# Split-precision float32r products for one half of the third MLP layer's contraction in the final dense stage

A Trainium2 kernel in raw Bass, reviewed for correctness before it was run.

## The reference

~~~python
import numpy as np
import jax
import jax.numpy as jnp
def _softmax(x, axis=-1):
    return jax.nn.softmax(x, axis=axis)
def _gelu(x):
    return jax.nn.gelu(x, approximate=True)
def _silu(x):
    return jax.nn.silu(x)
def _sigmoid(x):
    return jax.nn.sigmoid(x)
def _layernorm(x, axis=-1, eps=1e-05):
    m = jnp.mean(x, axis=axis, keepdims=True)
    v = jnp.var(x, axis=axis, keepdims=True)
    return (x - m) / jnp.sqrt(v + eps)
def _scatter_add(tgt, idx, src, axis=0):
    return tgt.at[idx].add(src)
def _segment_sum(src, seg, n):
    return jax.ops.segment_sum(src, seg, n)
kernel_name = 'mk_gnn_preln_d2_gnn_r64_d87d3c'
def setup_inputs(seed: int=0):
    np.random.seed(seed)
    _w = jnp.asarray
    def _rec_inputs():
        import jax
        import jax.numpy as jnp
        _gk = jax.random.key(seed)
        x = -0.0003713 + 1 * jax.random.normal(jax.random.fold_in(_gk, 1), (100000, 128), jnp.float32)
        src = jax.random.randint(jax.random.fold_in(_gk, 2), (25000,), 0, 100000, jnp.int32)
        dst = jnp.minimum((100000 * jax.random.uniform(jax.random.fold_in(_gk, 3), (25000,)) ** 2.0).astype(jnp.int32), 99999)
        _o = jnp.argsort(dst, stable=True)
        src = src[_o]
        dst = dst[_o]
        edge_attr_64 = 0.000189758 + 1.00013 * jax.random.normal(jax.random.fold_in(_gk, 13), (25000, 64), jnp.float32)
        return (x, src, dst, edge_attr_64)
    x, src, dst, edge_attr_64 = _rec_inputs()
    def _L0_gnn_setup():
        import jax, jax.numpy as jnp
        import numpy as np
        N_NODES = 100000
        N_EDGES = 12500
        F_IN = 128
        def _seg_mean(vals, idx, deg, n):
            s = jax.ops.segment_sum(vals, idx, num_segments=n)
            return s / jnp.maximum(deg, 1.0)[:, None]
        key = jax.random.key(seed)
        ks = jax.random.split(key, 8)
        feat = jax.random.normal(ks[0], (N_NODES, F_IN), dtype=jnp.float32)
        src = jax.random.randint(ks[1], (N_EDGES,), 0, N_NODES, dtype=jnp.int32)
        dst = jax.random.randint(ks[2], (N_EDGES,), 0, N_NODES, dtype=jnp.int32)
        scale1 = 1.0 / np.sqrt(3 * F_IN)
        W1 = jax.random.normal(ks[3], (3 * F_IN, F_IN), dtype=jnp.float32) * scale1
        b1 = jax.random.normal(ks[4], (F_IN,), dtype=jnp.float32) * scale1
        W2 = jax.random.normal(ks[5], (3 * F_IN, F_IN), dtype=jnp.float32) * scale1
        b2 = jax.random.normal(ks[6], (F_IN,), dtype=jnp.float32) * scale1
        return {'feat': feat, 'src': src, 'dst': dst, 'W1': W1, 'b1': b1, 'W2': W2, 'b2': b2}
    _L0_gnn_all = _L0_gnn_setup()
    _L0_gnn_in = {k: v for k, v in _L0_gnn_all.items() if k in ('W1', 'b1', 'W2', 'b2')}
    del _L0_gnn_all
    def _L1_gnn_setup():
        import jax, jax.numpy as jnp
        import numpy as np
        N_NODES = 50000
        N_EDGES = 12500
        N_GRAPHS = 64
        NEG_SLOPE = 0.01
        def leaky_relu(x):
            return jnp.where(x >= 0, x, NEG_SLOPE * x)
        key = jax.random.key(seed)
        ks = jax.random.split(key, 10)
        x = jax.random.normal(ks[0], (N_NODES, 128), dtype=jnp.float32)
        edge_index = jax.random.randint(ks[1], (2, N_EDGES), 0, N_NODES, dtype=jnp.int64)
        edge_attr = jax.random.normal(ks[2], (N_EDGES, 64), dtype=jnp.float32)
        u = jax.random.normal(ks[3], (N_GRAPHS, 64), dtype=jnp.float32)
        batch = jnp.sort(jax.random.randint(ks[4], (N_NODES,), 0, N_GRAPHS, dtype=jnp.int64))
        s1 = 1.0 / np.sqrt(256)
        w1 = jax.random.uniform(ks[5], (256, 256), jnp.float32, -s1, s1)
        b1 = jnp.zeros((256,), jnp.float32)
        w2 = jax.random.uniform(ks[6], (256, 256), jnp.float32, -s1, s1)
        b2 = jnp.zeros((256,), jnp.float32)
        w3 = jax.random.uniform(ks[7], (256, 128), jnp.float32, -s1, s1)
        b3 = jnp.zeros((128,), jnp.float32)
        return {'x': x, 'edge_index': edge_index, 'edge_attr': edge_attr, 'u': u, 'batch': batch, 'w1': w1, 'b1': b1, 'w2': w2, 'b2': b2, 'w3': w3, 'b3': b3}
    _L1_gnn_all = _L1_gnn_setup()
    _L1_gnn_in = {k: v for k, v in _L1_gnn_all.items() if k in ('u', 'w1', 'b1', 'w2', 'b2', 'w3', 'b3')}
    del _L1_gnn_all
    return {'x': x, 'src': src, 'dst': dst, 'edge_attr_64': edge_attr_64, 'L0_gnn_W1': _L0_gnn_in['W1'], 'L0_gnn_b1': _L0_gnn_in['b1'], 'L0_gnn_W2': _L0_gnn_in['W2'], 'L0_gnn_b2': _L0_gnn_in['b2'], 'L1_gnn_u': _L1_gnn_in['u'], 'L1_gnn_w1': _L1_gnn_in['w1'], 'L1_gnn_b1': _L1_gnn_in['b1'], 'L1_gnn_w2': _L1_gnn_in['w2'], 'L1_gnn_b2': _L1_gnn_in['b2'], 'L1_gnn_w3': _L1_gnn_in['w3'], 'L1_gnn_b3': _L1_gnn_in['b3']}
def reference(x, src, dst, edge_attr_64, L0_gnn_W1, L0_gnn_b1, L0_gnn_W2, L0_gnn_b2, L1_gnn_u, L1_gnn_w1, L1_gnn_b1, L1_gnn_w2, L1_gnn_b2, L1_gnn_w3, L1_gnn_b3):
    import jax
    import jax.numpy as jnp
    def _L0_gnn_ref(feat, src, dst, W1, b1, W2, b2):
        import jax, jax.numpy as jnp
        import numpy as np
        N_NODES = 100000
        N_EDGES = 12500
        F_IN = 128
        def _seg_mean(vals, idx, deg, n):
            s = jax.ops.segment_sum(vals, idx, num_segments=n)
            return s / jnp.maximum(deg, 1.0)[:, None]
        n = feat.shape[0]
        ones = jnp.ones((src.shape[0],), dtype=feat.dtype)
        deg_in = jax.ops.segment_sum(ones, dst, num_segments=n)
        deg_out = jax.ops.segment_sum(ones, src, num_segments=n)
        def layer(h, W, b, act):
            fwd_neigh = _seg_mean(h[src], dst, deg_in, n)
            bwd_neigh = _seg_mean(h[dst], src, deg_out, n)
            out = jnp.concatenate([h, fwd_neigh, bwd_neigh], axis=1) @ W + b
            return act(out)
        h = layer(feat, W1, b1, jax.nn.relu)
        h = layer(h, W2, b2, lambda x: x)
        return h
    def _L1_gnn_ref(x, edge_index, edge_attr, u, batch, w1, b1, w2, b2, w3, b3):
        import jax, jax.numpy as jnp
        import numpy as np
        N_NODES = 50000
        N_EDGES = 12500
        N_GRAPHS = 64
        NEG_SLOPE = 0.01
        def leaky_relu(x):
            return jnp.where(x >= 0, x, NEG_SLOPE * x)
        col = edge_index[1]
        agg = jax.ops.segment_sum(edge_attr, col, num_segments=x.shape[0])
        h = jnp.concatenate([x, agg, u[batch]], axis=1)
        h = leaky_relu(h @ w1 + b1)
        h = leaky_relu(h @ w2 + b2)
        return h @ w3 + b3
    edge_index = jnp.stack([src, dst])
    batch0 = jnp.zeros((100000,), jnp.int32)
    h = jnp.maximum(_layernorm(x, axis=-1), 0.0)
    x = x + _L0_gnn_ref(h, src, dst, L0_gnn_W1, L0_gnn_b1, L0_gnn_W2, L0_gnn_b2)
    h = jnp.maximum(_layernorm(x, axis=-1), 0.0)
    x = x + _L1_gnn_ref(h, edge_index, edge_attr_64, L1_gnn_u, batch0, L1_gnn_w1, L1_gnn_b1, L1_gnn_w2, L1_gnn_b2, L1_gnn_w3, L1_gnn_b3)
    return x
_drawn_inputs = setup_inputs
def setup_inputs(seed=0):
    import zlib
    import numpy as np
    out = dict(_drawn_inputs(seed))
    spreads = {'L1_gnn_b1': (0.0, 0.564), 'L1_gnn_b2': (0.0, 0.1), 'L1_gnn_b3': (0.0, 0.1)}
    factors = {'edge_attr_64': 2.998}
    for name, (base, spread) in spreads.items():
        noise = np.random.default_rng([zlib.crc32(name.encode()), seed]).standard_normal(out[name].shape)
        drawn = base * np.exp(spread * noise) if base else spread * noise
        out[name] = jnp.asarray(drawn.astype(out[name].dtype))
    for name, factor in factors.items():
        out[name] = (out[name] * factor).astype(out[name].dtype)
    return out
~~~

## The kernel before

This version passed the check below.

Parts that the change does not touch are left out, as marked.

~~~python
from contextlib import ExitStack
import concourse.bass as bass
from concourse import mybir
ALU = mybir.AluOpType
ACT = mybir.ActivationFunctionType
F32 = mybir.dt.float32
F32R = mybir.dt.float32r
BF16 = mybir.dt.bfloat16
F16 = mybir.dt.float16
I32 = mybir.dt.int32
P = 128
EPS = 1e-5
SLOPE = 0.01
def gnn_kernel(nc, x, src, dst, edge_attr, W1, b1, W2, b2, u, w1, b1m, w2, b2m, w3, b3, out):
    N, F = x.shape
    E, FA = edge_attr.shape
    H = w1.shape[1]
    HB = H // P
    ROW = F + FA
    T = 4
    BLK = T * P
    EG = 2 * P
    G = (E + EG - 1) // EG
    GS = 2 * EG
    STEPS = 2 * G
    assert F == P and 2 * FA == P and (STEPS - 1) * BLK < N <= STEPS * BLK and STEPS % 4 == 0
    TAIL = E - (G - 1) * EG
    HI = STEPS * T
    NK = HI * P
    assert N + EG <= NK
    DUMP = NK
    NR = NK + GS
    HALF = HI // 2
    assert (NR - N) % 8 == 0 and (NR - N) // 8 <= P and NR % (4 * P) == 0
    CH = 7
    CW = HI // CH
    assert CW * CH == HI and CW <= P and HALF <= 512
    pre1 = nc.dram_tensor("pre1", (NR, F), F32, kind="Internal").ap()
    node1 = nc.dram_tensor("node1", (NR, ROW), F32, kind="Internal").ap()
    msg1 = nc.dram_tensor("msg1", (G, P, 4, F), F32, kind="Internal").ap()
    msg2 = nc.dram_tensor("msg2", (G, P, 2, F), F32, kind="Internal").ap()
    keyrow = nc.dram_tensor("keyrow", (G, GS), F32, kind="Internal").ap()
    recip_in = nc.dram_tensor("recip_in", (NK, 1), F32, kind="Internal").ap()
    recip_out = nc.dram_tensor("recip_out", (NK, 1), F32, kind="Internal").ap()
    with ExitStack() as ctx:
        def sb(name, shape, dt=F32):
            return ctx.enter_context(nc.sbuf_tensor(name, shape, dt))
        def during(stage):
            return lambda name, shape, dt=F32: stage.enter_context(nc.sbuf_tensor(name, shape, dt))
        def sem(name):
            return ctx.enter_context(nc.semaphore(name))
        bank = [ctx.enter_context(nc.psum_tensor(f"bank{i}", [P, 512], F32)) for i in range(8)]
        ident = sb("ident", [P, P])
        later = sb("later", [P, GS])
        dumpcol = sb("dumpcol", [P, 4])
        W1s = sb("W1s", [P, 3, F])
        W2s = sb("W2s", [P, 3, F])
        b1col = sb("b1col", [P, 1])
        b2s = sb("b2s", [P, F])
        w1x = sb("w1x", [P, H])
        w1a = sb("w1a", [P, H])
        w1u = sb("w1u", [FA, H])
        u0 = sb("u0", [FA, 1])
        w2s = sb("w2s", [P, HB, H])
        w1x_hi, w1x_lo = sb("w1x_hi", [P, H], F32R), sb("w1x_lo", [P, H], F32R)
        w1a_hi, w1a_lo = sb("w1a_hi", [P, H], F32R), sb("w1a_lo", [P, H], F32R)
        w2_hi, w2_lo = sb("w2_hi", [P, HB, H], F32R), sb("w2_lo", [P, HB, H], F32R)
        w3s = sb("w3s", [P, HB, F])
        b3s = sb("b3s", [P, F])
        bias1 = sb("bias1", [P, HB])
        bias2 = sb("bias2", [P, HB])
        bias1_small = sb("bias1_small", [P, HB])
        bias2_small = sb("bias2_small", [P, HB])
        keys = sb("keys", [P, 2, 4, G])
        repkey = sb("repkey", [P, 4, G])
        recip = sb("recip", [P, 4, G])
        recip_buf = sb("recip_buf", [P, 4, 2])
        eps = sb("eps", [P, 1])
        rows = sb("rows", [P, 4, 6, F])
        resid = sb("resid", [P, 4, T, F])
        normed = sb("normed", [P, 4, 6, F])
        stats = sb("stats", [P, 4, 6, 6])
        moments = sb("moments", [P, 4, 6, 2])
        spread = sb("spread", [P, 4, 6])
        rstd = sb("rstd", [P, 4, 6])
        index = sb("index", [P, 4, 4], I32)
        hT = sb("hT", [P, 4, 6, P])
# ... lines 88 to 107 left out
            own = during(stage)
            group_msg = own("group_msg", [P, 2, 4, ROW])
            keyall = own("keyall", [P, 2, GS])
            same = own("same", [P, 2, 4, GS])
            masked = own("masked", [P, 4, GS])
            repeats = own("repeats", [P, 2, 4])
            todump = own("todump", [P, 2, 4])
            rep_index = own("rep_index", [P, 2, 4], I32)
            summed = own("summed", [P, 2, 4, ROW])
        with ExitStack() as stage:
            own = during(stage)
            h_hi, h_lo = own("h_hi", [P, BLK], F32R), own("h_lo", [P, BLK], F32R)
            a_parts = own("a_parts", [P, BLK], F32R)
            small1 = own("small1", [P, HB, BLK])
            z1 = own("z1", [P, 2, HB, BLK])
            z1_hi, z1_lo = own("z1_hi", [P, 2, HB, BLK], F32R), own("z1_lo", [P, 2, HB, BLK], F32R)
            small2 = own("small2", [P, HB, BLK])
            z2 = own("z2", [P, HB, BLK])
        block = ctx.enter_context(nc.Block())
        s_w = sem("weights_loaded")
        s_bias = sem("mlp_biases_loaded")
        s_pool_const = sem("pool_constants")
        s_pads = sem("ids_pads_written")
        s_ids = sem("ids_loaded")
        s_zeroed = sem("rows_and_columns_zeroed")
        s_idsf = sem("ids_as_floats")
        s_keyrow = sem("keyrow_stored")
        s_keysT = sem("keys_transposed")
        s_keys = sem("keys_ready")
        s_vprep = sem("vector_prelude_steps")
        s_onehot = sem("onehots_written")
        s_count = sem("onehots_counted")
        s_deg = sem("degrees_ready")
        s_degT = sem("degrees_transposed")
        s_degc = sem("degrees_copied")
        s_recip = sem("recip_tables_stored")
        s_ub = sem("u_product_ready")
# ... lines 145 to 183 left out
                    self.moved = sem(f"{n}_offset_chosen")
                self.index = sem(f"{n}_index_ready")
                self.mm = sem(f"{n}_summed_product")
                self.copied = sem(f"{n}_sums_copied")
                self.done = [sem(f"{n}_added{b}") for b in range(2)]
        passed = {nc.scalar.engine: sem("scalar_waits_passed"), nc.vector.engine: sem("vector_waits_passed"), nc.gpsimd.engine: sem("pool_waits_passed")}
        A, C = Dense("a"), Dense("c")
        B, D = Scatter("b"), Scatter("d")
        e_load = [sem(f"e_rows_loaded{b}") for b in range(4)]
        e_x = [sem(f"e_x_added{b}") for b in range(4)]
        e_store = [sem(f"e_out_stored{b}") for b in range(4)]
        e_stats, e_moments, e_spread = sem("e_stats"), sem("e_moments"), sem("e_spread")
        e_rstd, e_normed, e_resid = sem("e_rstd"), sem("e_normed"), sem("e_resid_biased")
        e_T, e_hi, e_ahi, e_lo = sem("e_transposed"), sem("e_h_hi"), sem("e_a_hi"), sem("e_h_and_a_lo")
        e_L1, e_small1, e_z1 = sem("e_L1"), sem("e_small1"), sem("e_z1")
        e_z1hi, e_z1lo = sem("e_z1_hi"), sem("e_z1_lo")
        s_whi, s_split = sem("weights_rounded"), sem("weights_split")
        e_L2, e_small2, e_z2 = sem("e_L2"), sem("e_small2"), sem("e_z2")
        e_L3, e_out = sem("e_L3"), sem("e_out")
        def sweep(eng, n, step):
            step(0)
            with eng.Fori(1, n - 2) as j:
                step(j)
            for j in range(n - 2, n):
                step(j)
        class Step:
            def __init__(self, q, r):
                q, self.b = q + r // 4, r % 4
                self.k, self.turn, self.g, self.half = q * 4 + self.b, q + 1, q * 2 + self.b // 2, self.b % 2
                self.known = isinstance(q, int)
                self.exists = not self.known or 0 <= self.k < STEPS
                self.last = self.known and self.k == STEPS - 1
            def after(self, n):
                return not self.known or self.k >= n
        def ticks(eng, tick, lag):
            for t in range(8):
                tick(lambda n, t=t: Step(0, t - n))
            with eng.Fori(2, STEPS // 4 - 1) as q:
                for t in range(4):
                    tick(lambda n, t=t: Step(q, t - n))
            for t in range(4 + lag):
                tick(lambda n, t=t: Step(STEPS // 4 - 1, t - n))
        def hold(eng):
            eng.sem_inc(passed[eng.engine], 1)
        def before(g, n):
            return not isinstance(g, int) or g >= n
        def block_of(table, st):
            base = N - BLK if st.last else st.k * BLK
            return table[bass.ds(base, BLK), :].rearrange("(p t) f -> p t f", t=T)
        @block.sync
        def _(sp):
            for dst_ap, src_ap in ((W1s[:], W1.rearrange("(c p) f -> p c f", p=P)),
                                   (W2s[:], W2.rearrange("(c p) f -> p c f", p=P)),
                                   (b2s[:], b2.rearrange("(a f) -> a f", a=1).to_broadcast([P, F])),
                                   (w1x[:], w1[0:F, :]), (w1a[0:FA, :], w1[F:ROW, :]), (w1a[FA:P, :], w1[F:ROW, :]),
                                   (w1u[:], w1[ROW:ROW + FA, :]),
                                   (u0[:], u[0:1, :].rearrange("a f -> f a")),
                                   (w2s[:], w2.rearrange("(c p) f -> p c f", p=P)),
                                   (w3s[:], w3.rearrange("(c p) f -> p c f", p=P)),
                                   (b3s[:], b3.rearrange("(a f) -> a f", a=1).to_broadcast([P, F]))):
                sp.dma_start(dst_ap, src_ap).then_inc(s_w, 16)
# ... lines 245 to 250 left out
            for col, vec in ((bias1, b1m), (bias2, b2m), (b1col, b1)):
                sp.dma_start(col[:], vec.rearrange("(m p) -> p m", p=P), allow_slow_non_contiguous=True).then_inc(s_bias, 16)
            sp.wait_ge(s_idsf, 1)
            sp.dma_start(keyrow, ids[:]).then_inc(s_keyrow, 16)
# ... lines 255 to 266 left out
            def dense(S, source, target):
                def load(st):
                    if st.after(4):
                        sp.wait_ge(S.normed if S is A else S.T, st.k - 3)
                    sp.dma_start(rows[:, st.b, 0:T, :], block_of(source, st)).then_inc(S.load[st.b], 16)
                def tick(at):
                    st = at(3)
                    if st.exists:
# ... lines 275 to 288 left out
                for k in range(3):
                    load(Step(0, k))
                ticks(sp, tick, 3)
            def scatter(S, X, msg, with_attr):
                if not with_attr:
# ... lines 294 to 313 left out
            dense(A, x, pre1)
            scatter(B, A, msg1, False)
            for b in range(2):
                sp.wait_ge(B.done[b], 64 * G // 2)
            dense(C, pre1, node1)
            scatter(D, C, msg2, True)
            for b in range(2):
                sp.wait_ge(D.done[b], 64 * G // 2)
# ... lines 322 to 328 left out
            for k in range(2):
                load(Step(0, k))
            def tick(at):
                st = at(-2)
                if st.exists:
                    load(st)
                st = at(4)
                if st.exists:
# ... lines 337 to 339 left out
                    sp.dma_start(block_of(out, st), rows[:, st.b, 0:T, :]).then_inc(e_store[st.b], 16)
            ticks(sp, tick, 4)
            for b in range(4):
                sp.wait_ge(e_store[b], 16 * STEPS // 4)
        @block.gpsimd
        def _(pool):
# ... lines 346 to 349 left out
            pool.iota(iota_hi[:], pattern=[[1, HALF]], base=0, channel_multiplier=0,
                      allow_small_or_imprecise_dtypes=True).then_inc(s_pool_const, 1)
            pool.iota(iota_lo[:], pattern=[[1, 2 * P]], base=0, channel_multiplier=0,
                      allow_small_or_imprecise_dtypes=True).then_inc(s_pool_const, 1)
            pool.iota(dumpi[:], pattern=[[P, 4]], base=DUMP, channel_multiplier=1).then_inc(s_pool_const, 1)
            pool.wait_ge(s_pool_const, 6)
# ... lines 356 to 408 left out
            for k in range(2):
                gather_recip(Step(0, k))
            def tick(at):
                st = at(-2)
                if st.exists:
                    gather_recip(st)
                st = at(-3)
                if st.exists:
                    gather(A, st, x)
            ticks(pool, tick, 0)
            pool.wait_ge(s_kept, STEPS)
            scatter(B, A, pre1, F)
            for b in range(2):
                pool.wait_ge(B.done[b], 64 * G // 2)
            ticks(pool, lambda at: gather(C, at(0), pre1), 0)
            pool.wait_ge(C.T, STEPS)
            scatter(D, C, node1, ROW)
            def add_x(st):
                pool.wait_ge(e_load[st.b], 32 * st.turn)
                pool.dma_start(node_out[:, st.b, :, 0:F], block_of(x, st), accum_op=ALU.add).then_inc(e_x[st.b], 16)
            add_x(Step(0, 0))
            def tick(at):
                st = at(-1)
                if st.exists:
                    add_x(st)
                st = at(0)
                if st.exists:
                    b = st.b
                    pool.wait_ge(e_x[b], 16 * st.turn)
                    if st.after(4):
                        pool.wait_ge(e_out, st.k - 3)
                    for s in range(T):
                        last = pool.tensor_tensor(resid[:, b, s, :], node_out[:, b, s, 0:F], b3s[:], ALU.add)
                    last.then_inc(e_resid, 1)
                st = at(2)
                if st.exists:
                    for m in range(HB):
                        pool.wait_ge(e_z1hi, st.k * HB + (m + 1))
                        if st.after(2):
                            pool.wait_ge(e_L2, st.k * HB + (HB - 2 * HB))
                        pool.tensor_tensor(z1_lo[:, st.b % 2, m, :], z1[:, st.b % 2, m, :], z1_hi[:, st.b % 2, m, :].bitcast(F32),
                                           ALU.subtract).then_inc(e_z1lo, 1)
            ticks(pool, tick, 2)
        @block.scalar
        def _(act):
            act.wait_ge(s_keys, 1)
            def stage_index(S, st):
                if st.after(4):
                    act.wait_ge(S.gather[st.b], (32 if S is A else 16) * (st.turn - 1))
                    if S is A:
                        act.wait_ge(S.recip[st.b], 16 * (st.turn - 1))
                act.activation(index[:, st.b, :].rearrange("p (a s) -> p a s", a=2),
                               keys[:, :, st.half::2, bass.ds(st.g, 1)].rearrange("p a s g -> p a (s g)"),
                               ACT.Copy).then_inc(S.index, 1)
            def copy_hT(S, st):
                bias = b1col[:, 0:1] if S is C else 0.0
                act.wait_ge(S.T, st.k + 1)
                o = 2 * (st.b % 2)
                act.activation(hT[:, st.b, 0:4, :].rearrange("p s f -> p (s f)"), bank[o][:], ACT.Relu, bias=bias)
                e = 2 if S is A else 1
                act.activation(hT[:, st.b, T:T + e, :].rearrange("p s f -> p (s f)"), bank[o + 1][:, 0:e * P], ACT.Relu,
                               bias=bias).then_inc(S.hT, 1)
            def copy_edge(S, st):
# ... lines 472 to 474 left out
                products = bank[5 + 2 * (st.b % 2)]
                last = act.activation(edge_out[:, st.b, 0, :], products[:, 0:P], ACT.Copy,
                                      scale=endscale[:, st.b:st.b + 1] if S is A else recip[:, st.half, bass.ds(st.g, 1)])
                if S is A:
                    last = act.activation(edge_out[:, st.b, 1, :], products[:, P:2 * P], ACT.Copy,
                                          scale=rstd[:, st.b, T + 1:T + 2])
                last.then_inc(S.edge, 1)
            act.wait_ge(s_eps, 1)
            for k in range(3):
                stage_index(A, Step(0, k))
            def tick(at):
                st = at(1)
                if st.exists:
# ... lines 488 to 494 left out
                    act.wait_ge(A.recip[st.b], 16 * st.turn)
                    act.activation(recip[:, st.half, bass.ds(st.g, 1)], recip_buf[:, st.b, 0:1], ACT.Copy)
                    act.wait_ge(A.rstd, st.k + 1)
                    act.activation(endscale[:, st.b:st.b + 1], recip_buf[:, st.b, 0:1], ACT.Copy,
                                   scale=rstd[:, st.b, T:T + 1]).then_inc(s_kept, 1)
                st = at(3)
                if st.exists:
# ... lines 502 to 504 left out
                    act.activation(node_out[:, st.b, :, 0:F], bank[4 + 2 * (st.b % 2)][:].rearrange("p (t f) -> p t f", t=T),
                                   ACT.Copy).then_inc(A.node, 1)
                    act.wait_ge(s_kept, st.k + 1)
                    copy_edge(A, st)
# ... lines 509 to 516 left out
                if st.exists:
                    copy_hT(A, st)
            ticks(act, tick, 3)
            def end_index(S, g, b):
                act.activation(index[:, b, 0:2], (keys[:, 1, 2:4, bass.ds(g, 1)] if S is B else
                                                  keys[:, 0, 0:2, bass.ds(g, 1)]).rearrange("p s g -> p (s g)"),
                               ACT.Copy).then_inc(S.end_index, 1)
            def end_rows(S, g, b, uses):
                act.wait_ge(S.end[b], 32 * uses)
# ... lines 526 to 532 left out
            def end_messages(S, g, b, uses):
                if S is B:
                    act.activation(recip[:, 2:4, bass.ds(g, 1)].rearrange("p s g -> p (s g)"), recip_buf[:, b, :],
                                   ACT.Copy).then_inc(s_src_kept, 1)
                    act.wait_ge(S.msg[b], 16 * uses)
                    for s in range(2):
                        last = act.activation(group_msg[:, b, 2 + s, 0:F], group_msg[:, b, 2 + s, 0:F], ACT.Copy,
                                              scale=recip_buf[:, b, s:s + 1])
                else:
# ... lines 542 to 545 left out
                    for s in range(2):
                        last = act.activation(group_msg[:, b, 2 + s, 0:F], bank[2 + b][:, s * P:(s + 1) * P], ACT.Copy,
                                              scale=recip[:, 2 + s, bass.ds(g, 1)])
                last.then_inc(S.end_msg, 1)
            def scatter(S):
# ... lines 551 to 554 left out
                def step(g, b, uses):
                    if S is B:
# ... lines 557 to 559 left out
                        for c in range(2):
                            last = act.activation(summed[:, b, 2 * c:2 * c + 2, 0:F],
                                                  bank[4 + 2 * b + c][:].rearrange("p (s f) -> p s f", s=2)[:, :, 0:F],
                                                  ACT.Copy)
                        last.then_inc(S.copied, 1)
                    if not isinstance(g, int) or g + 1 < G:
# ... lines 566 to 569 left out
            for k in range(3):
                stage_index(C, Step(0, k))
            def tick(at):
                st = at(-3)
                if st.exists:
# ... lines 575 to 578 left out
                st = at(2)
                if st.exists:
                    act.wait_ge(C.mm, st.k + 1)
                    copy_edge(C, st)
            act.wait_ge(s_kept, STEPS)
            act.wait_ge(s_src_kept, G)
            ticks(act, tick, 2)
            scatter(D)
            act.wait_ge(s_b1c, 4)
            def scaled(st, products, first_bank, bias_small, small, ready):
                for m in range(HB):
                    act.wait_ge(products, st.k * HB + (m + 1))
                    act.activation(small[:, m, :], bank[first_bank + m][:], ACT.Identity, scale=SLOPE,
                                   bias=bias_small[:, m:m + 1]).then_inc(ready, 1)
            def tick(at):
                st = at(4)
                if st.exists:
                    scaled(st, e_L2, 2, bias2_small, small2, e_small2)
                st = at(2)
                if st.exists:
                    scaled(st, e_L1, 0, bias1_small, small1, e_small1)
                st = at(1)
                if st.exists:
                    act.wait_ge(e_T, st.k + 1)
                    act.activation(h_hi[:], bank[5][:], ACT.Relu).then_inc(e_hi, 1)
                    act.activation(a_parts[:], bank[6][:], ACT.Copy).then_inc(e_ahi, 1)
                st = at(2)
                if st.exists:
                    for m in range(HB):
                        act.wait_ge(e_z1, st.k * HB + (m + 1))
                        if st.after(2):
                            act.wait_ge(e_L2, st.k * HB + (HB - 2 * HB))
                        act.activation(z1_hi[:, st.b % 2, m, :], z1[:, st.b % 2, m, :], ACT.Copy).then_inc(e_z1hi, 1)
                st = at(0)
                if st.exists:
                    act.wait_ge(e_moments, st.k + 1)
                    act.activation(spread[:, st.b, 0:T], moments[:, st.b, 0:T, 1], ACT.Sqrt, bias=eps[:, 0:1])\
                        .then_inc(e_spread, 1)
            ticks(act, tick, 4)
        @block.vector
        def _(dve):
# ... lines 620 to 639 left out
                    dve.tensor_scalar(onehot_lo[:, s, :], iota_lo[:], hilo[:, 1, s, bass.ds(g, 1)], None, ALU.is_equal)
                    dve.tensor_scalar(onehot_hi[:, s, :], iota_hi[:], hilo[:, 0, s, bass.ds(g, 1)], None, ALU.is_equal)\
                        .then_inc(s_onehot, 1)
            sweep(dve, G // 2, lambda j: [onehots(j * 2 + b) for b in range(2)])
            dve.wait_ge(s_count, 4 * G)
            for c in range(2):
                blocks = degree[:, c].rearrange("p (h l) -> p l h", l=2)
                for h in range(2):
                    last = dve.tensor_scalar(blocks[:, h, :], bank[2 * c + h][:, 0:HALF], 1.0, None, ALU.max)
                last.then_inc(s_vprep, 1)
                dve.wait_ge(s_vprep, 6 + c)
                dve.reciprocal(degree[:, c], degree[:, c]).then_inc(s_deg, 1)
            for c in range(2):
                dve.wait_ge(s_degT, c + 1)
                dve.tensor_copy(degree_T[:, c, 0:4, :], bank[4 + 2 * c][0:CW, :].rearrange("p (c f) -> p c f", f=P))
                dve.tensor_copy(degree_T[:, c, 4:CH, :], bank[5 + 2 * c][0:CW, 0:(CH - 4) * P].rearrange("p (c f) -> p c f", f=P))\
                    .then_inc(s_degc, 1)
            dve.wait_ge(s_w, 16 * 11)
            pairs = ((w1x, w1x_hi, w1x_lo), (w1a, w1a_hi, w1a_lo), (w2s, w2_hi, w2_lo))
            for w, hi, _ in pairs:
                dve.tensor_copy(hi[:], w[:]).then_inc(s_whi, 1)
            dve.wait_ge(s_whi, len(pairs))
            for w, hi, lo in pairs:
                dve.tensor_tensor(lo[:], w[:], hi[:].bitcast(F32), ALU.subtract).then_inc(s_split, 1)
            dve.wait_ge(s_ub, 1)
            dve.wait_ge(s_bias, 48)
            dve.tensor_tensor(bias1[:], bank[0][:, 0:HB], bias1[:], ALU.add).then_inc(s_b1c, 1)
            dve.wait_ge(s_b1c, 1)
            dve.tensor_scalar(bias1_small[:], bias1[:], SLOPE, None, ALU.mult).then_inc(s_b1c, 1)
            dve.tensor_scalar(bias2_small[:], bias2[:], SLOPE, None, ALU.mult).then_inc(s_b1c, 2)
            def stats_of(st, s_stats, n, source):
                for s in range(n):
                    last = dve.bn_stats(stats[:, st.b, s, :], source(st.b, s))
                last.then_inc(s_stats, 1)
            def moments_of(st, s_stats, s_moments, n):
                dve.wait_ge(s_stats, st.k + 1)
                hold(dve)
                for s in range(n):
                    last = dve.bn_aggr(moments[:, st.b, s, :], stats[:, st.b, s, :])
                last.then_inc(s_moments, 1)
            def rstd_of(st, s_spread, s_rstd, n):
                dve.wait_ge(s_spread, st.k + 1)
                dve.reciprocal(rstd[:, st.b, 0:n], spread[:, st.b, 0:n]).then_inc(s_rstd, 1)
            def normalise(st, s_rstd, s_normed, s_read, n, source):
# ... lines 684 to 686 left out
                for s in range(n):
                    last = dve.tensor_scalar(normed[:, st.b, s, :], source(st.b, s), moments[:, st.b, s, 0:1],
                                             rstd[:, st.b, s:s + 1], ALU.subtract, ALU.mult)
                last.then_inc(s_normed, 1)
            def tick(at):
                st, previous = at(0), at(1)
                if st.exists:
# ... lines 694 to 705 left out
                if previous.exists:
                    normalise(previous, A.rstd, A.normed, A.T, T, lambda b, s: rows[:, b, s, :])
            ticks(dve, tick, 1)
            def same_keys(S, g, b, uses):
                dve.wait_ge(S.keyall[b], 16 * uses)
# ... lines 711 to 716 left out
            def scatter_B(S):
                def step(g, b, uses):
# ... lines 719 to 723 left out
                    dve.tensor_tensor(todump[:, b, :], dumpcol[:], keys[:, 1, :, bass.ds(g, 1)].rearrange("p s g -> p (s g)"),
                                      ALU.subtract).then_inc(S.todump, 1)
                    dve.wait_ge(S.todump, g + 1)
                    dve.scalar_tensor_tensor(out=todump[:, b, :], in0=repeats[:, b, :], scalar=0.0, in1=todump[:, b, :],
# ... lines 728 to 737 left out
            scatter_B(B)
            def tick(at):
                st = at(2)
                if st.exists:
# ... lines 742 to 744 left out
                    dve.tensor_tensor(node_out[:, st.b, :, 0:F], bank[4 + 2 * (st.b % 2)][:].rearrange("p (t f) -> p t f", t=T),
                                      b2s[:].unsqueeze(1).to_broadcast([P, T, F]), ALU.add).then_inc(C.node, 1)
            ticks(dve, tick, 2)
            same_keys(D, 0, 0, 1)
            def step(g, b, uses):
# ... lines 750 to 761 left out
            def leaky(st, small_ready, first_bank, bias, small, z, ready):
                for m in range(HB):
                    dve.wait_ge(small_ready, st.k * HB + (m + 1))
                    dve.scalar_tensor_tensor(out=z[:, m, :], in0=bank[first_bank + m][:], scalar=bias[:, m:m + 1],
                                             in1=small[:, m, :], op0=ALU.add, op1=ALU.max).then_inc(ready, 1)
            def tick(at):
                st = at(1)
                if st.exists:
# ... lines 770 to 772 left out
                if st.exists:
                    leaky(st, e_small2, 2, bias2, small2, z2, e_z2)
                st = at(2)
                if st.exists:
# ... lines 777 to 802 left out
        def _(pe):
# ... lines 804 to 819 left out
            for c in range(2):
                pe.wait_ge(s_deg, c + 1)
                cols = degree[:, c].rearrange("p (q r) -> p r q", r=CH)
                for r in range(CH):
                    last = pe.transpose(bank[4 + 2 * c + r // 4][0:CW, (r % 4) * P:(r % 4 + 1) * P], cols[:, r, :], ident[:])
                last.then_inc(s_degT, 1)
            pe.wait_ge(s_w, 16 * 11)
            for m in range(HB):
                last = pe.matmul(bank[0][:, m:m + 1], w1u[:, m * P:(m + 1) * P], u0[:], start=True, stop=True)
            last.then_inc(s_ub, 1)
            def dense_transposes(S, st, source, ready):
# ... lines 831 to 837 left out
            def dense_products(S, st, W):
# ... lines 839 to 842 left out
                for s in range(T):
                    o = bank[4 + 2 * (st.b % 2)][:, s * P:(s + 1) * P]
                    pe.matmul(o, hT[:, st.b, s, :], W[:, 0, :], start=True, stop=True)
                for s in range(2 if S is A else 1):
                    last = pe.matmul(bank[5 + 2 * (st.b % 2)][:, s * P:(s + 1) * P], hT[:, st.b, T + s, :],
                                     W[:, 1 + s, :], start=True, stop=True)
                last.then_inc(S.mm, 1)
            def scatter(S, with_attr):
# ... lines 851 to 857 left out
                def end_products(g, b):
# ... lines 859 to 861 left out
                    for s in range(2):
                        last = pe.matmul(bank[2 + b][:, s * P:(s + 1) * P], hT[:, b, s, :], W2s[:, 2, :],
                                         start=True, stop=True)
                    last.then_inc(S.end_mm, 1)
                if with_attr:
# ... lines 867 to 890 left out
            pe.wait_ge(s_b1c, 1)
            def tick(at):
                if at(2).exists:
                    dense_products(A, at(2), W1s)
                if at(1).exists:
                    dense_transposes(A, at(1), normed, a_ready)
            ticks(pe, tick, 2)
            pe.wait_ge(A.edge, STEPS)
            scatter(B, False)
            def c_ready(st):
                pe.wait_ge(C.load[st.b], 16 * st.turn)
                pe.wait_ge(C.gather[st.b], 16 * st.turn)
            pe.wait_ge(B.copied, G)
            def tick(at):
                if at(1).exists:
                    dense_transposes(C, at(1), rows, c_ready)
                if at(2).exists:
                    dense_products(C, at(2), W2s)
            ticks(pe, tick, 2)
            pe.wait_ge(C.edge, STEPS)
            pe.wait_ge(C.node, STEPS)
            scatter(D, True)
            pe.wait_ge(D.copied, G)
            def tick(at):
                st = at(2)
                if st.exists:
                    pe.wait_ge(e_lo, st.k + 1)
                    for m in range(HB):
                        c = slice(m * P, (m + 1) * P)
                        if st.after(1):
                            pe.wait_ge(e_z1, st.k * HB + (m + 1 - HB))
                        pe.matmul(bank[m][:], w1x_hi[:, c], h_hi[:], start=True, stop=False)
                        pe.matmul(bank[m][:], w1x_hi[:, c], h_lo[:], start=False, stop=False)
                        pe.matmul(bank[m][:], w1x_lo[:, c], h_hi[:], start=False, stop=False)
                        pe.matmul(bank[m][:], w1a_hi[:, c], a_parts[:], start=False, stop=False)
                        pe.matmul(bank[m][:], w1a_lo[0:FA, c], a_parts[0:FA, :], start=False, stop=True).then_inc(e_L1, 1)
                st = at(1)
                if st.exists:
                    pe.wait_ge(e_normed, st.k + 1)
                    if st.after(1):
                        pe.wait_ge(e_lo, st.k)
                    for s in range(T):
                        pe.transpose(bank[5][:, s * P:(s + 1) * P], normed[:, st.b, s, :], ident[:])
                        last = pe.transpose(bank[6][:, s * P:(s + 1) * P],
                                            node_out[:, st.b, s, F:F + P], ident[:])
                    last.then_inc(e_T, 1)
                st = at(4)
                if st.exists:
                    pe.wait_ge(e_z2, st.k * HB + HB)
                    if st.after(1):
                        pe.wait_ge(e_out, st.k)
                    for s in range(T):
                        for c in range(HB):
                            last = pe.matmul(bank[4][:, s * P:(s + 1) * P], z2[:, c, s * P:(s + 1) * P], w3s[:, c, :],
                                             start=(c == 0), stop=(c == HB - 1))
                    last.then_inc(e_L3, 1)
                st = at(3)
                if st.exists:
                    pe.wait_ge(e_z1lo, st.k * HB + HB)
                    d = st.b % 2
                    for m in range(HB):
                        cols = slice(m * P, (m + 1) * P)
                        if st.after(1):
                            pe.wait_ge(e_z2, st.k * HB + (m + 1 - HB))
                        for c in range(HB):
                            pe.matmul(bank[2 + m][:], w2_hi[:, c, cols], z1_hi[:, d, c, :], start=(c == 0), stop=False)
                            pe.matmul(bank[2 + m][:], w2_hi[:, c, cols], z1_lo[:, d, c, :], start=False, stop=False)
                            last = pe.matmul(bank[2 + m][:], w2_lo[:, c, cols], z1_hi[:, d, c, :], start=False,
                                             stop=(c == HB - 1))
                        last.then_inc(e_L2, 1)
            pe.wait_ge(s_split, 3)
            ticks(pe, tick, 4)
_INS = ['x', 'src', 'dst', 'edge_attr_64', 'L0_gnn_W1', 'L0_gnn_b1', 'L0_gnn_W2', 'L0_gnn_b2', 'L1_gnn_u',
        'L1_gnn_w1', 'L1_gnn_b1', 'L1_gnn_w2', 'L1_gnn_b2', 'L1_gnn_w3', 'L1_gnn_b3']
def kernel(**inputs):
    import numpy as _np
    import concourse.bacc as _bacc
    from concourse import mybir as _mybir
    from concourse.bass_utils import run_bass_kernel_spmd as _run
    nc = _bacc.Bacc("TRN2", target_bir_lowering=False, num_devices=1)
    arrays, args = {}, []
    for name in _INS:
        a = _np.ascontiguousarray(inputs[name])
        arrays[f"in_{name}_dram"] = a
        args.append(nc.dram_tensor(f"in_{name}_dram", a.shape, _mybir.dt.from_np(a.dtype), kind="ExternalInput").ap())
    shape = arrays["in_x_dram"].shape
    args.append(nc.dram_tensor("out_0_dram", shape, _mybir.dt.from_np(_np.dtype('float32')), kind="ExternalOutput").ap())
    gnn_kernel(nc, *args)
    r = _run(nc, [arrays], core_ids=[0])
    return r.results[0]["out_0_dram"]
~~~

## The change

The last layer of the node MLP multiplied fp32 `z2` by fp32 `w3s`. This version replaces the chunk-0 half of that contraction with three float32r products, hi·hi, lo·hi and hi·lo, as layers one and two already do. The Scalar engine rounds `z2[:, 0, :]` into `z2_hi`, the Pool engine subtracts to get `z2_lo`, and the Vector engine splits the weights once into `w3_hi` and `w3_lo`. PE runs the fp32 chunk first so that the split can finish while PE is busy.

~~~diff
--- before.py
+++ after.py
@@ -65,8 +65,9 @@
         w1x_hi, w1x_lo = sb("w1x_hi", [P, H], F32R), sb("w1x_lo", [P, H], F32R)
         w1a_hi, w1a_lo = sb("w1a_hi", [P, H], F32R), sb("w1a_lo", [P, H], F32R)
         w2_hi, w2_lo = sb("w2_hi", [P, HB, H], F32R), sb("w2_lo", [P, HB, H], F32R)
         w3s = sb("w3s", [P, HB, F])
+        w3_hi, w3_lo = sb("w3_hi", [P, F], F32R), sb("w3_lo", [P, F], F32R)
         b3s = sb("b3s", [P, F])
         bias1 = sb("bias1", [P, HB])
         bias2 = sb("bias2", [P, HB])
         bias1_small = sb("bias1_small", [P, HB])
@@ -122,8 +123,9 @@
             z1 = own("z1", [P, 2, HB, BLK])
             z1_hi, z1_lo = own("z1_hi", [P, 2, HB, BLK], F32R), own("z1_lo", [P, 2, HB, BLK], F32R)
             small2 = own("small2", [P, HB, BLK])
             z2 = own("z2", [P, HB, BLK])
+            z2_hi, z2_lo = own("z2_hi", [P, BLK], F32R), own("z2_lo", [P, BLK], F32R)
         block = ctx.enter_context(nc.Block())
         s_w = sem("weights_loaded")
         s_bias = sem("mlp_biases_loaded")
         s_pool_const = sem("pool_constants")
@@ -198,8 +200,9 @@
         e_L1, e_small1, e_z1 = sem("e_L1"), sem("e_small1"), sem("e_z1")
         e_z1hi, e_z1lo = sem("e_z1_hi"), sem("e_z1_lo")
         s_whi, s_split = sem("weights_rounded"), sem("weights_split")
         e_L2, e_small2, e_z2 = sem("e_L2"), sem("e_small2"), sem("e_z2")
+        e_z2hi, e_z2lo = sem("e_z2_hi"), sem("e_z2_lo")
         e_L3, e_out = sem("e_L3"), sem("e_out")
         def sweep(eng, n, step):
             step(0)
             with eng.Fori(1, n - 2) as j:
@@ -439,17 +442,21 @@
                         pool.wait_ge(e_out, st.k - 3)
                     for s in range(T):
                         last = pool.tensor_tensor(resid[:, b, s, :], node_out[:, b, s, 0:F], b3s[:], ALU.add)
                     last.then_inc(e_resid, 1)
+                st = at(4)
+                if st.exists:
+                    pool.wait_ge(e_z2hi, st.k + 1)
+                    pool.tensor_tensor(z2_lo[:], z2[:, 0, :], z2_hi[:].bitcast(F32), ALU.subtract).then_inc(e_z2lo, 1)
                 st = at(2)
                 if st.exists:
                     for m in range(HB):
                         pool.wait_ge(e_z1hi, st.k * HB + (m + 1))
                         if st.after(2):
                             pool.wait_ge(e_L2, st.k * HB + (HB - 2 * HB))
                         pool.tensor_tensor(z1_lo[:, st.b % 2, m, :], z1[:, st.b % 2, m, :], z1_hi[:, st.b % 2, m, :].bitcast(F32),
                                            ALU.subtract).then_inc(e_z1lo, 1)
-            ticks(pool, tick, 2)
+            ticks(pool, tick, 4)
         @block.scalar
         def _(act):
             act.wait_ge(s_keys, 1)
             def stage_index(S, st):
@@ -593,8 +600,10 @@
             def tick(at):
                 st = at(4)
                 if st.exists:
                     scaled(st, e_L2, 2, bias2_small, small2, e_small2)
+                    act.wait_ge(e_z2, st.k * HB + 1)
+                    act.activation(z2_hi[:], z2[:, 0, :], ACT.Copy).then_inc(e_z2hi, 1)
                 st = at(2)
                 if st.exists:
                     scaled(st, e_L1, 0, bias1_small, small1, e_small1)
                 st = at(1)
@@ -654,14 +663,14 @@
                 dve.tensor_copy(degree_T[:, c, 0:4, :], bank[4 + 2 * c][0:CW, :].rearrange("p (c f) -> p c f", f=P))
                 dve.tensor_copy(degree_T[:, c, 4:CH, :], bank[5 + 2 * c][0:CW, 0:(CH - 4) * P].rearrange("p (c f) -> p c f", f=P))\
                     .then_inc(s_degc, 1)
             dve.wait_ge(s_w, 16 * 11)
-            pairs = ((w1x, w1x_hi, w1x_lo), (w1a, w1a_hi, w1a_lo), (w2s, w2_hi, w2_lo))
+            pairs = ((w1x[:], w1x_hi, w1x_lo), (w1a[:], w1a_hi, w1a_lo), (w2s[:], w2_hi, w2_lo), (w3s[:, 0, :], w3_hi, w3_lo))
             for w, hi, _ in pairs:
-                dve.tensor_copy(hi[:], w[:]).then_inc(s_whi, 1)
+                dve.tensor_copy(hi[:], w).then_inc(s_whi, 1)
             dve.wait_ge(s_whi, len(pairs))
             for w, hi, lo in pairs:
-                dve.tensor_tensor(lo[:], w[:], hi[:].bitcast(F32), ALU.subtract).then_inc(s_split, 1)
+                dve.tensor_tensor(lo[:], w, hi[:].bitcast(F32), ALU.subtract).then_inc(s_split, 1)
             dve.wait_ge(s_ub, 1)
             dve.wait_ge(s_bias, 48)
             dve.tensor_tensor(bias1[:], bank[0][:, 0:HB], bias1[:], ALU.add).then_inc(s_b1c, 1)
             dve.wait_ge(s_b1c, 1)
@@ -939,11 +948,16 @@
                     pe.wait_ge(e_z2, st.k * HB + HB)
                     if st.after(1):
                         pe.wait_ge(e_out, st.k)
                     for s in range(T):
-                        for c in range(HB):
-                            last = pe.matmul(bank[4][:, s * P:(s + 1) * P], z2[:, c, s * P:(s + 1) * P], w3s[:, c, :],
-                                             start=(c == 0), stop=(c == HB - 1))
+                        cols = slice(s * P, (s + 1) * P)
+                        for c in range(1, HB):
+                            pe.matmul(bank[4][:, cols], z2[:, c, cols], w3s[:, c, :], start=(c == 1), stop=False)
+                        if s == 0:
+                            pe.wait_ge(e_z2lo, st.k + 1)
+                        pe.matmul(bank[4][:, cols], z2_hi[:, cols], w3_hi[:], start=False, stop=False)
+                        pe.matmul(bank[4][:, cols], z2_lo[:, cols], w3_hi[:], start=False, stop=False)
+                        last = pe.matmul(bank[4][:, cols], z2_hi[:, cols], w3_lo[:], start=False, stop=True)
                     last.then_inc(e_L3, 1)
                 st = at(3)
                 if st.exists:
                     pe.wait_ge(e_z1lo, st.k * HB + HB)
@@ -957,9 +971,9 @@
                             pe.matmul(bank[2 + m][:], w2_hi[:, c, cols], z1_lo[:, d, c, :], start=False, stop=False)
                             last = pe.matmul(bank[2 + m][:], w2_lo[:, c, cols], z1_hi[:, d, c, :], start=False,
                                              stop=(c == HB - 1))
                         last.then_inc(e_L2, 1)
-            pe.wait_ge(s_split, 3)
+            pe.wait_ge(s_split, 4)
             ticks(pe, tick, 4)
 _INS = ['x', 'src', 'dst', 'edge_attr_64', 'L0_gnn_W1', 'L0_gnn_b1', 'L0_gnn_W2', 'L0_gnn_b2', 'L1_gnn_u',
         'L1_gnn_w1', 'L1_gnn_b1', 'L1_gnn_w2', 'L1_gnn_b2', 'L1_gnn_w3', 'L1_gnn_b3']
 def kernel(**inputs):
~~~

## The check

The check is the build for the chip, then a run in the instruction-level simulator with its race detector on. The run must end, and the outputs must be finite and agree with the reference within bounds. The ways it can end:

A. it passes
B. a data race: two accesses to the same memory (SBUF, PSUM or DRAM) that nothing orders, a PSUM bank conflict among them
C. a semaphore race: a wait that different increments can meet, or an increment or clear that is not ordered with a wait and can change what the wait sees
D. deadlock or hang: instructions wait on each other for ever, whether the build finds the cycle, the simulator stops, or the run times out
E. NaN or inf turns up in an output or on the way
F. wrong values: finite, but they differ from the reference by more than the check allows
G. a read of memory that was never written or still holds another tile's data, or an access out of bounds
H. the build refuses the kernel: no space, an operand or instruction that the hardware rules do not allow, or a check of the builder such as low-precision accumulation
I. the chip stops the program with an error

## The review, before the run

**Order of work inside the Pool tick (least trusted).** `ticks` passes `at(n) = Step(0, t - n)`, so in Pool tick t `at(0).k = t` and `at(4).k = t - 4`.

The `at(0)` part runs `if st.after(4): pool.wait_ge(e_out, st.k - 3)`. This protects `resid[:, b]`, which has four slots, so step t reuses the slot of step t-4. PE's `pe.wait_ge(e_out, st.k)` before the products of step k shows one increment per step. The Pool wait therefore means that output t-4 is finished.

The new block follows it in the same tick and the same in-order stream: `pool.wait_ge(e_z2hi, st.k + 1)`, then the subtraction with `.then_inc(e_z2lo, 1)`, for step t-4.

The first full trip, t = 4:
- Pool waits for `e_out >= 1`, so output 0 must exist. Only after that would it write `z2_lo` for step 0 and raise `e_z2lo` to 1.
- PE in tick 4 issues the chunk-1 matmul of step 0, then stops at `pe.wait_ge(e_z2lo, st.k + 1)`, which is `e_z2lo >= 1`.
- `last.then_inc(e_L3, 1)` comes after that wait, so `e_L3` stays 0.
- The Vector code that raises `e_out` is left out. It must consume `bank[4]` after `e_L3`, because PE uses `e_out` as its permission to overwrite that bank.

The cycle is Pool `e_out` → Vector `e_L3` → PE `e_z2lo` → Pool. Nothing else visible increments `e_z2lo`. The old Pool tick had no work feeding the third layer, so its `e_out` wait was harmless. Putting the `at(4)` block ahead of the `at(0)` block would break this cycle.

**Is that point reached?** Ticks 0 to 3 skip the `e_out` wait. Pool writes `z1_lo` for steps 0 and 1 in ticks 2 and 3. PE runs layer two of step 0 in tick 3. Scalar then makes `small2`, Vector makes `z2`, and Scalar makes `z2_hi`. Every earlier wait can be met, so the stages meet at tick 4.

**Scalar's new wait.** `act.wait_ge(e_z2, st.k * HB + 1)` follows the `small2` writes for the same step. Vector needs only those plus work from Scalar's earlier ticks, so no cycle is visible here.

**`z2_hi`, single buffer.** Scalar overwrites it at step k after waiting on `e_L2` of step k. PE issues layer two of k after layer three of k-1, so PE's reads are finished. Pool's read of k-1 is ordered through `e_z2lo`, PE and `e_L2`. Safe.

**`z2_lo`, single buffer.** Pool waits on `e_z2hi` of k, which follows `e_L2` of k and so follows PE's last read. Safe.

**`z2` reuse.** Pool's and Scalar's reads of chunk 0 precede Vector's next write, through PE, `e_L2` and `e_small2`. Safe.

**Weight splits.** `pairs` has four entries, `s_whi` waits for `len(pairs)`, and PE waits for `s_split` at 4. `w3s[:, 0, :]` and `w3_hi` are both [128, 128]. Safe.

**Accumulation group.** With HB = 2, `range(1, HB)` gives only c = 1. It starts the group, three matmuls continue it, and the last has `stop=True`. Each 128-column group of `bank[4]` closes before the next opens. Safe.

**Drain ticks.** `ticks(pool, tick, 4)` gives the extra trips that `at(4)` needs, so `e_z2lo` would total STEPS. The count is right; the position is wrong.

**Space and dtypes.** The additions are 1 KiB per partition for the weights and 4 KiB for `z2_hi` and `z2_lo`. The visible buffers leave room. The float32r writes repeat forms that the previous version already used on Scalar, Pool and Vector.

**Numerics.** The dropped lo·lo term is the same omission as in layers one and two.

Chances: A 3%, B 1%, C 1%, D 93%, E 0.3%, F 0.5%, G 0.2%, H 0.8%, I 0.2%.

Forecast: D

## The result

The version deadlocked.

~~~text
DeadlockException: Deadlock detected!
simulate(): machine quiescent with 52 timeline(s) still parked — deadlock:
  core 0 I-1710: parked on SemWait { wait: SyncWait { sync_type: semaphore, id: 249, ant_name: Some("e_out"), wait_mode: sem_ge_imm, wait_value: Some(1), wait_reg: None }, receive_overhead_ns: 35 }
  core 0 I-1711: parked on DeviceAcquire { device: Engine { engine: Pool, component: WAIT_STAGE }, role: OTHER, parts: DeviceParts { mask: 65535, mode: 0 } }
  core 0 I-1712: parked on DeviceAcquire { device: Engine { engine: Pool, component: WAIT_STAGE }, role: OTHER, parts: DeviceParts { mask: 65535, mode: 0 } }
  core 0 I-1713: parked on DeviceAcquire { device: Engine { engine: Pool, component: WAIT_STAGE }, role: OTHER, parts: DeviceParts { mask: 65535, mode: 0 } }
  core 0 I-1715: parked on DeviceAcquire { device: Engine { engine: Pool, component: WAIT_STAGE }, role: OTHER, parts: DeviceParts { mask: 65535, mode: 0 } }
  core 0 I-1717: parked on DeviceAcquire { device: Engine { engine: Pool, component: WAIT_STAGE }, role: OTHER, parts: DeviceParts { mask: 65535, mode: 0 } }
  core 0 I-3015: parked on SemWait { wait: SyncWait { sync_type: semaphore, id: 243, ant_name: Some("e_L2"), wait_mode: sem_ge_imm, wait_value: Some(3), wait_reg: None }, receive_overhead_ns: 8 }
  core 0 I-3017: parked on DeviceAcquire { device: Engine { engine: Activation, component: WAIT_STAGE }, role: OTHER, parts: DeviceParts { mask: 65535, mode: 0 } }
  core 0 I-3019: parked on DeviceAcquire { device: Engine { engine: Activation, component: WAIT_STAGE }, role: OTHER, parts: DeviceParts { mask: 65535, mode: 0 } }
  core 0 I-3021: parked on DeviceAcquire { device: Engine { engine: Activation, component: WAIT_STAGE }, role: OTHER, parts: DeviceParts { mask: 65535, mode: 0 } }
  core 0 I-3023: parked on DeviceAcquire { device: Engine { engine: Activation, component: WAIT_STAGE }, role: OTHER, parts: DeviceParts { mask: 65535, mode: 0 } }
  core 0 I-3025: parked on DeviceAcquire { device: Engine { engine: Activation, component: WAIT_STAGE }, role: OTHER, parts: DeviceParts { mask: 65535, mode: 0 } }
  core 0 I-3026: parked on DeviceAcquire { device: Engine { engine: Activation, component: WAIT_STAGE }, role: OTHER, parts: DeviceParts { mask: 65535, mode: 0 } }
  core 0 I-3028: parked on DeviceAcquire { device: Engine { engine: Activation, component: WAIT_STAGE }, role: OTHER, parts: DeviceParts { mask: 65535, mode: 0 } }
[cut]
~~~

## The repair

A later version passed the same check. Against the failing version:

~~~diff
--- before.py
+++ after.py
@@ -428,39 +428,39 @@
             scatter(D, C, node1, ROW)
             def add_x(st):
                 pool.wait_ge(e_load[st.b], 32 * st.turn)
                 pool.dma_start(node_out[:, st.b, :, 0:F], block_of(x, st), accum_op=ALU.add).then_inc(e_x[st.b], 16)
             add_x(Step(0, 0))
             def tick(at):
                 st = at(-1)
                 if st.exists:
                     add_x(st)
+                st = at(4)
+                if st.exists:
+                    pool.wait_ge(e_z2hi, st.k + 1)
+                    pool.tensor_tensor(z2_lo[:], z2[:, 0, :], z2_hi[:].bitcast(F32), ALU.subtract).then_inc(e_z2lo, 1)
+                st = at(2)
+                if st.exists:
+                    for m in range(HB):
+                        pool.wait_ge(e_z1hi, st.k * HB + (m + 1))
+                        if st.after(2):
+                            pool.wait_ge(e_L2, st.k * HB + (HB - 2 * HB))
+                        pool.tensor_tensor(z1_lo[:, st.b % 2, m, :], z1[:, st.b % 2, m, :], z1_hi[:, st.b % 2, m, :].bitcast(F32),
+                                           ALU.subtract).then_inc(e_z1lo, 1)
                 st = at(0)
                 if st.exists:
                     b = st.b
                     pool.wait_ge(e_x[b], 16 * st.turn)
                     if st.after(4):
                         pool.wait_ge(e_out, st.k - 3)
                     for s in range(T):
                         last = pool.tensor_tensor(resid[:, b, s, :], node_out[:, b, s, 0:F], b3s[:], ALU.add)
                     last.then_inc(e_resid, 1)
-                st = at(4)
-                if st.exists:
-                    pool.wait_ge(e_z2hi, st.k + 1)
-                    pool.tensor_tensor(z2_lo[:], z2[:, 0, :], z2_hi[:].bitcast(F32), ALU.subtract).then_inc(e_z2lo, 1)
-                st = at(2)
-                if st.exists:
-                    for m in range(HB):
-                        pool.wait_ge(e_z1hi, st.k * HB + (m + 1))
-                        if st.after(2):
-                            pool.wait_ge(e_L2, st.k * HB + (HB - 2 * HB))
-                        pool.tensor_tensor(z1_lo[:, st.b % 2, m, :], z1[:, st.b % 2, m, :], z1_hi[:, st.b % 2, m, :].bitcast(F32),
-                                           ALU.subtract).then_inc(e_z1lo, 1)
             ticks(pool, tick, 4)
         @block.scalar
         def _(act):
             act.wait_ge(s_keys, 1)
             def stage_index(S, st):
                 if st.after(4):
                     act.wait_ge(S.gather[st.b], (32 if S is A else 16) * (st.turn - 1))
                     if S is A:
                         act.wait_ge(S.recip[st.b], 16 * (st.turn - 1))
~~~

## Which parts matter

Each of these was run through the same check:

- only the part of the repair at lines 437 to 445 (from `st = at(0)`) of the failing version: deadlocked, as before
- only the part of the repair at lines 458 to 458 (from `ticks(pool, tick, 4)`) of the failing version: failed with a data race ("RaceCondition: Single-core race (core 0) / WRITE(resid) without proper synchronization with prior op WRITE(resid) which is Pool instruction #1978, but this WRITE is only synchronized with Pool instructions through #15. / Prior Instruction I-1673 :  PL TensorTensor wait:S[e_x_added0]>=16 out=[dt.float32@resid_set:[[2048, 128], [1, 128]]] in=[dt.float32@node_out_set:[[4096, 128], [1, 128]], dt.float32@b3s_set:[[128, 128], [1, 128]]] op=AluOpType.add ")

## Why

**Code order on the two engines.** The Pool tick of the last stage runs its `at(0)` block ahead of its `at(4)` and `at(2)` blocks. That block holds `pool.wait_ge(e_out, st.k - 3)`, guarded by `st.after(4)`. The new `at(4)` block stands below it. It is the only code shown that raises `e_z2lo`, with `.then_inc(e_z2lo, 1)`.

In PE's `at(4)` block, the new `pe.wait_ge(e_z2lo, st.k + 1)` stands above the split products and above `last.then_inc(e_L3, 1)`.

**Arithmetic.** In tick t, `at(0).k` is t and `at(4).k` is t - 4. The guard first holds in tick 4, one of the eight peeled ticks, and there the wait is `e_out >= 4 - 3 = 1`. That is output 0.

- Pool waits for output 0 before it reaches the subtraction of step 0.
- PE, in its own tick 4, waits for `e_z2lo >= 1` before it can finish layer three of step 0 and raise `e_L3`.
- The increment of `e_out` is in lines left out. PE waits on `e_out` before it writes `bank[4]` again, so `e_out` must follow the reading of that bank, and so follow `e_L3`.

This closes the ring: Pool on `e_out`, Vector on `e_L3`, PE on `e_z2lo`, and `e_z2lo` on Pool.

**The tool's message.** I-1710 is parked on `e_out` with `wait_value: Some(1)`. The following Pool entries wait for Pool's `WAIT_STAGE`, behind it.

On Activation, I-3015 waits for `e_L2` at 3. Among the `e_L2` waits shown on Scalar, only `scaled` gives an odd number: `st.k * HB + (m + 1)` is 3 for step 1, m = 0. That is in Scalar's tick 5. Scalar had therefore already issued the `z2_hi` rounding of step 0, in tick 4.

PE issues layer two of step 1 in tick 4, below its layer-three block. A PE stopped at `e_z2lo` accounts for the missing third `e_L2`. The entries for PE and Vector are not in the printed part of the message, so those two links come from the code, the Vector one by inference because its lines are left out.

**The repair.** It leaves every wait and count as it was and moves `at(0)` below `at(4)` and `at(2)`. Pool now produces `z2_lo` of step t - 4 before it waits for output t - 4. The wait that protects the four `resid` slots remains. This is a cure, and the version passed.

**The runs of parts.** By the line numbers, the two parts are the halves of one move. Lines 437 to 445 are the old `at(0)` block, and line 458 is where it is inserted.

- The first half alone removes the block and the only visible increment of `e_resid`. It deadlocked, but which wait hung is not printed. The consumer of `e_resid` is presumably in the left-out lines.
- The second half alone leaves the block in twice. That fits the race between two Pool writes of `resid`, whose prior write waits for `e_x_added0` at 16, the first turn. The race stopped that run, so it says nothing about the deadlock.

Neither run tests a smaller move.

**What is not needed.** `at(2)` stood below the `e_out` wait in the version that passed, so raising only the `at(4)` block should be enough (not run). The weight split, the buffers, the matmul flags and `ticks(pool, tick, 4)` are unchanged in the repaired version, so none of them had to change for the kernel to pass.

## On a chip

Yes, a chip would be expected to hang. The Trainium skill's "PSUM — Partial Sum Buffer" page says the Pool queue is strict FIFO, so nothing behind the blocked wait could raise `e_z2lo`, and "Debugging Trainium Hangs" lists unsatisfiable semaphore waits as a cause of kernel hangs. No chip run is shown.

## The review in hindsight

The review was right about both the letter and the place. The deciding step was to put numbers into both waits for one tick: "Pool waits for `e_out >= 1`, so output 0 must exist. Only after that would it write `z2_lo` for step 0". It then followed `e_z2lo` through PE to `e_L3`. It also separated the count from the position ("The count is right; the position is wrong") and named the reordering that the repair contains.

One sentence is too strong: "The old Pool tick had no work feeding the third layer". The old tick already wrote `z1_lo` under `at(2)`, below the same `e_out` wait, and that feeds layer two and through it layer three. It was harmless because it served step t - 2 while the wait concerned output t - 4. The accurate statement is that no older work below the wait belonged to step t - 4 or earlier. This does not change the forecast.

## What to carry to other kernels

When an engine gets a new job inside a software-pipelined tick, list the waits already above the job and work out which step each one waits for. If the job feeds that same step's result or an earlier one's, the wait cannot be met while it stands above the job, even when all totals of increments and waits agree. If the wait is moved below the job, the accesses that it protects must stay behind it. Check the first tick in which a guard such as `st.after(4)` lets the wait through. When a repair moves a block, a run of one half of the move shows a missing or a doubled block and says nothing about a smaller cure.
